# A change to a kernel

A Trainium2 kernel in Tile. Each change is traced through the code before it is run; then its result is given, and at the end why.

## The inputs

From the reference program:

~~~python
kernel_name = 'mk_adj_preln_d4_adj_512_17d222'
~~~

The reference program's inputs, by name, type and shape:

~~~text
x: float32 [128, 64, 512]
adj: float32 [128, 64, 64]
nodemask: float32 [128, 64]
L0_gnn_Wqk: float32 [512, 1024]
L0_gnn_Wv: float32 [512, 512]
L1_gnn_Wq_w: float32 [512, 512]
L1_gnn_Wq_b: float32 [512]
L1_gnn_Wk_w: float32 [512, 512]
L1_gnn_Wk_b: float32 [512]
L1_gnn_Wv_w: float32 [512, 512]
L1_gnn_Wv_b: float32 [512]
L2_gnn_Wq: float32 [512, 512]
L2_gnn_bq: float32 [512]
L2_gnn_Wk: float32 [512, 512]
L2_gnn_bk: float32 [512]
L2_gnn_Wv: float32 [512, 512]
L2_gnn_bv: float32 [512]
L2_gnn_Wo: float32 [512, 512]
L2_gnn_bo: float32 [512]
L3_gnn_Wv: float32 [512, 512]
L3_gnn_bv: float32 [512]
L3_gnn_aw: float32 [1024, 1]
L3_gnn_ab: float32 [1]
L3_gnn_Wk: float32 [3, 512, 512]
L3_gnn_bk: float32 [3, 512]
~~~

## The kernel

This version passes the check below.

~~~python
from contextlib import ExitStack
import concourse.bass as bass
import concourse.tile as tile
from concourse import mybir
from concourse.masks import make_identity
from concourse._compat import with_exitstack
FP = mybir.dt.float32
FR = mybir.dt.float32r
AF = mybir.ActivationFunctionType
ALU = mybir.AluOpType
AX = mybir.AxisListType
P = 128
N = 64
D = 512
K = D // P
HP = 4
TT = 4
T = TT * P
Q, B32 = 4, 32
X_PAIRS = 5
PS_MM = 5
EPS = 1e-5
class Split:
    def __init__(self, hi, lo):
        self.hi, self.lo = hi, lo
    def __getitem__(self, i):
        return Split(self.hi[i], self.lo[i])
@with_exitstack
def kernel_body(ctx: ExitStack, tc: tile.TileContext, a: dict, out: bass.AP):
    nc = tc.nc
    x_d, adj_d, adjT_d, mask_d = a["x"], a["adj"], a["adjT"], a["nodemask"]
    n_tok = x_d.shape[0]
    n_blk = n_tok // T
    const = ctx.enter_context(tc.tile_pool(name="const", bufs=1))
    wpool = ctx.enter_context(tc.tile_pool(name="weights", bufs=1))
    big = ctx.enter_context(tc.tile_pool(name="big", bufs=2))
    med = ctx.enter_context(tc.tile_pool(name="med", bufs=2))
    small = ctx.enter_context(tc.tile_pool(name="small", bufs=2))
    dram = ctx.enter_context(tc.tile_pool(name="dram", bufs=1, space=bass.MemoryType.DRAM))
    ps_mm = ctx.enter_context(tc.tile_pool(name="ps_mm", bufs=PS_MM, space=bass.MemoryType.PSUM))
    ps_sc = ctx.enter_context(tc.tile_pool(name="ps_sc", bufs=8 - PS_MM, space=bass.MemoryType.PSUM))
    def psum(name: str, shape=None):
        return ps_mm.tile(shape or [P, D], FP, tag="mm", name=name)
    def matmul3(ps, u, v, start: bool, stop: bool):
        nc.tensor.matmul(ps, u.hi, v.hi, start=start, stop=False)
        nc.tensor.matmul(ps, u.hi, v.lo, start=False, stop=False)
        nc.tensor.matmul(ps, u.lo, v.hi, start=False, stop=stop)
    def split_into(s, src):
        nc.scalar.copy(s.hi, src)
        nc.vector.tensor_tensor(s.lo, src, s.hi.bitcast(FP), ALU.subtract)
    def split_tile(pool, shape, tag: str, name: str, **kw):
        return Split(
            pool.tile(shape, FR, tag=f"{tag}h", name=f"{name}h", **kw),
            pool.tile(shape, FR, tag=f"{tag}l", name=f"{name}l", **kw),
        )
    xs = {}
    def load_x(l: int, i: int):
        x = big.tile([P, 2, D], FP, tag="x", name=f"x{l}_{i}", bufs=X_PAIRS)
        nc.sync.dma_start(x, x_pair(x_d, i) if l == 0 else xs[l, i])
        return x
    def x_pair(d, i: int):
        return d[2 * i * P : 2 * (i + 1) * P, :].rearrange("(t p) d -> p t d", p=P)
    def load_adj(l: int, b: int):
        d = adj_d if l in (0, 2) else adjT_d
        t = med.tile([P, TT, N], FP, tag="adj", name=f"adj{l}_{b}", bufs=3)
        nc.sync.dma_start(t, d[b * T : (b + 1) * T, :].rearrange("(t p) j -> p t j", p=P))
        return t
    n_raw = [0]
    def raw(name: str, k: int):
        n_raw[0] += 1
        w = wpool.tile([P, D], FP, tag="raw", name=f"raw{n_raw[0]}_{name}_{k}", bufs=3)
        nc.sync.dma_start(w, a[name][k * P : (k + 1) * P, :])
        return w
    def weight_slot(slot: int, name: str):
        return split_tile(wpool, [P, K, D], f"w{slot}", f"w_{name}")
    def weight(slot: int, name: str):
        w = weight_slot(slot, name)
        for k in range(K):
            split_into(w[:, k, :], raw(name, k))
        return w
    def column(name: str):
        c = const.tile([P, K], FP, tag=name, name=name)
        nc.sync.dma_start(c, a[name])
        return c
    def row(slot: int, name: str, src=None):
        r = const.tile([P, D], FP, tag=f"row{slot}", name=f"row_{name}")
        nc.sync.dma_start(r, (a[name] if src is None else src).to_broadcast([P, D]))
        return r
    def raw_pair(slot: int, u: str, v: str):
        w = split_tile(wpool, [P, K, D], f"w{slot}", f"raw_{u}_")
        pair = w.hi.bitcast(FP), w.lo.bitcast(FP)
        for k in range(K):
            for t, name in zip(pair, (u, v)):
                nc.sync.dma_start(t[:, k, :], a[name][k * P : (k + 1) * P, :])
        return pair
    def product_weight(slot: int, u, v, name: str):
        w = weight_slot(slot, name)
        pm = [psum(f"pw_{name}_{m}") for m in range(K)]
        for k in range(K):
            for m in range(K):
                nc.tensor.matmul(
                    pm[m], u[:, k, m * P : (m + 1) * P], v[:, k, :],
                    start=(k == 0), stop=(k == K - 1),
                )
        for m in range(K):
            split_into(w[:, m, :], pm[m])
        return w
    def spread(c, name: str):
        s = med.tile([P, K, P], FP, tag="h", name=f"spread_{name}")
        nc.vector.tensor_copy(s, c.unsqueeze(2).to_broadcast([P, K, P]))
        return s
    def rows_of(cs, w, name: str):
        ss = [spread(c, f"{name}{i}") for i, c in enumerate(cs)]
        ps = [psum(f"row_{name}{i}") for i in range(len(cs))]
        for k in range(K):
            wk = raw(w, k) if isinstance(w, str) else w[:, k, :]
            for s, p in zip(ss, ps):
                nc.tensor.matmul(p, s[:, k, :], wk, start=(k == 0), stop=(k == K - 1))
        return ps
    ident = const.tile([P, P], FP, tag="ident", name="ident")
    make_identity(nc, ident)
    ones_bd = const.tile([P, P], FP, tag="ones_bd", name="ones_bd")
    nc.gpsimd.memset(ones_bd, 0.0)
    for g in range(2):
        h = slice(g * N, (g + 1) * N)
        nc.vector.memset(ones_bd[h, h], 1.0)
    neghalf = const.tile([P, 2], FP, tag="neghalf", name="neghalf")
    nc.gpsimd.memset(neghalf, -0.5)
    bds = []
    for i in range(1):
        s = split_tile(const, [P, TT, P], f"bd{i}", f"bd{i}")
        nc.gpsimd.memset(s.hi.bitcast(FP), 0.0)
        nc.gpsimd.memset(s.lo.bitcast(FP), 0.0)
        bds.append(s)
    pbds = []
    for i in range(1):
        e = const.tile([P, HP, 2, P], FP, tag=f"pbd{i}", name=f"pbd{i}")
        nc.gpsimd.memset(e, 0.0)
        pbds.append(e)
    turn = {"bd": 0, "pbd": 0}
    def next_of(kind: str, buffers):
        turn[kind] += 1
        return buffers[turn[kind] % len(buffers)]
    dot_rows, add_rows = {}, {}
    class Block:
        pass
    dots = {}
    hqs = {}
    def normalise(l: int, i: int, x):
        n = f"{l}_{i}"
        stats = small.tile([P, 2, 6], FP, tag="stats", name=f"stats_{n}", bufs=2)
        mv = small.tile([P, 2, 2], FP, tag="mv", name=f"mv_{n}", bufs=2)
        for t in range(2):
            nc.vector.bn_stats(stats[:, t, :], x[:, t, :])
            nc.vector.bn_aggr(mv[:, t, :], stats[:, t, :])
        ve = small.tile([P, 2], FP, tag="ve", name=f"ve_{n}", bufs=2)
        nc.vector.tensor_scalar(ve, mv[:, :, 1], EPS, None, ALU.add)
        rstd = small.tile([P, 2], FP, tag="rstd", name=f"rstd_{n}", bufs=2)
        nc.gpsimd.tensor_tensor(rstd, ve, neghalf, ALU.pow)
        nmr = small.tile([P, 2], FP, tag="nmr", name=f"nmr_{n}", bufs=2)
        nc.vector.scalar_tensor_tensor(nmr, mv[:, :, 0], -1.0, rstd, ALU.mult, ALU.mult)
        if i == 0 and l in dot_rows:
            dots[l] = const.tile([P, 2, n_tok // P], FP, tag="dots", name=f"dots{l}")
        hq = med.tile([P, 2, D], FP, tag="hq", name=f"hq_{n}", bufs=2)
        for t in range(2):
            h = med.tile([P, D], FP, tag="h", name=f"h_{n}_{t}", bufs=2)
            nc.scalar.activation(
                h, x[:, t, :], AF.Relu, bias=nmr[:, t : t + 1], scale=rstd[:, t : t + 1]
            )
            for j, r in enumerate(dot_rows.get(l, ())):
                nc.vector.tensor_tensor_reduce(
                    hq[:, t, :], h, r, 1.0, 0.0, ALU.mult, ALU.add,
                    accum_out=dots[l][:, j, 2 * i + t : 2 * i + t + 1],
                )
            nc.vector.transpose(
                hq[:, t, :].rearrange("p (r k c) -> p r k c", r=Q, k=K),
                h.rearrange("p (k r f) -> p r k f", k=K, r=Q),
            )
        b, j = i // 2, i % 2
        if j == 0:
            hqs[l, b] = dram.tile(
                [TT, Q, B32, Q, D // Q], FP, tag=f"hq{l}_{b}", name=f"hq{l}_{b}"
            )
        nc.sync.dma_start(
            hqs[l, b][2 * j : 2 * j + 2].rearrange("t q f r c -> (q f) t (r c)"), hq
        )
    def tile_of(x, t: int):
        return x[t // 2][:, t % 2, :]
    finished = []
    def finish(l: int, b: int, t: int, x):
        if l == 3:
            nc.sync.dma_start(out[(b * TT + t) * P : (b * TT + t + 1) * P, :], tile_of(x, t))
        elif t % 2:
            finished.append((l, (b * TT + t) // 2, x[t // 2]))
    def flush():
        while finished:
            prepare_next(*finished.pop(0))
    def prepare_next(l: int, i: int, x):
        normalise(l + 1, i, x)
        if l + 1 in add_rows:
            r = add_rows[l + 1].unsqueeze(1).to_broadcast([P, 2, D])
            nc.gpsimd.tensor_tensor(x, x, r, ALU.add)
        xs[l + 1, i] = dram.tile([P, 2, D], FP, tag=f"xs{l + 1}_{i}", name=f"xs{l + 1}_{i}")
        nc.sync.dma_start(xs[l + 1, i], x)
    def load_block(l: int, b: int, queue=nc.scalar):
        s = Block()
        n = f"{l}_{b}"
        s.l, s.b, s.n = l, b, n
        hf = big.tile([P, K * T], FP, tag="hTf", name=f"hTf_{n}", bufs=2)
        hf4 = hf.rearrange("p (a c) -> p a c", a=TT * Q)
        for r in range(Q):
            queue.dma_start(
                hf4[r * B32 : (r + 1) * B32],
                hqs[l, b][:, :, :, r, :].rearrange("t q f c -> f (t q) c"),
            )
        s.hTf = hf.rearrange("p (t q k c) -> p t q k c", t=TT, q=Q, k=K)
        return s
    def load_rest(s, x=None):
        l, b = s.l, s.b
        s.adj = load_adj(l, b)
        if l == 0:
            mrow = med.tile([P, TT, N], FP, tag="mrow", name=f"mrow_{b}", bufs=1)
            m = mask_d[2 * TT * b : 2 * TT * (b + 1), :].rearrange("(t g) j -> g t j", g=2)
            for g in range(2):
                nc.sync.dma_start(
                    mrow[g * N : (g + 1) * N], m[g : g + 1].to_broadcast([N, TT, N])
                )
            nc.vector.tensor_tensor(s.adj, s.adj, mrow, ALU.mult)
        s.x = x or [load_x(l, 2 * b + j) for j in range(2)]
    def split_block(s):
        hT = s.hT = split_tile(big, [P, K, T], "hT", f"hT_{s.n}")
        for t in range(TT):
            src = s.hTf[:, t].rearrange("p q k c -> p k q c")
            c = slice(t * P, (t + 1) * P)
            hi, lo = (
                y[:, :, c].rearrange("p k (q c) -> p k q c", q=Q) for y in (hT.hi, hT.lo)
            )
            split_into(Split(hi, lo), src)
    def feature_major(tag: str, name: str):
        y = big.tile([P, K * T], FP, tag=tag, name=f"{tag}_{name}", bufs=1)
        return y.rearrange("p (k t) -> p k t", k=K)
    def project_m(hT, w, m: int, name: str):
        pm = psum(f"pm_{name}_{m}")
        for k in range(K):
            matmul3(pm, w[:, k, m * P : (m + 1) * P], hT[:, k, :], k == 0, k == K - 1)
        return pm
    def project_T(y, hT, w, bias, m: int, name: str):
        pm = project_m(hT, w, m, name)
        if bias is None:
            nc.scalar.copy(y[:, m, :], pm)
        else:
            nc.scalar.activation(y[:, m, :], pm, AF.Identity, bias=bias[:, m : m + 1])
    def project(hT, w, t: int, name: str, stop: bool = True):
        pm = psum(f"pm_{name}_{t}")
        for k in range(K):
            matmul3(pm, hT[:, k, t * P : (t + 1) * P], w[:, k, :], k == 0, stop and k == K - 1)
        return pm
    def products(uT, vT, name: str):
        ps = ps_sc.tile([P, TT, N], FP, tag="sc", name=f"sc_{name}")
        for t in range(TT):
            for k in range(K):
                for g in range(2):
                    c = slice(t * P + g * N, t * P + (g + 1) * N)
                    nc.tensor.matmul(
                        ps[g * N : (g + 1) * N, t, :].rearrange("p (q c) -> p q c", c=B32),
                        uT[:, k, c], vT[:, t, 2 * g : 2 * g + 2, k, :],
                        start=(k == 0), stop=(k == K - 1),
                    )
        return ps
    def normalised_bd(e, eps: float, name: str):
        den = ps_sc.tile([P, TT * N], FP, tag="sc", name=f"den_{name}")
        nc.tensor.matmul(den, ones_bd, e.rearrange("p t i -> p (t i)"), start=True, stop=True)
        r = small.tile([P, TT, N], FP, tag="r", name=f"r_{name}", bufs=2)
        rf = r.rearrange("p t i -> p (t i)")
        if eps:
            nc.vector.tensor_scalar(rf, den, eps, None, ALU.add)
            nc.vector.reciprocal(rf, rf)
        else:
            nc.vector.reciprocal(rf, den)
        nc.vector.tensor_tensor(r, e, r, ALU.mult)
        bd = next_of("bd", bds)
        for g in range(2):
            h = slice(g * N, (g + 1) * N)
            split_into(bd[h, :, h], r[h])
        return bd
    LATE = 9
    def layer0(s, w, hook, fill):
        b, x, hT = s.b, s.x, s.hT
        hook(0)
        uT = feature_major("uT", s.n)
        for m in range(K):
            project_T(uT, hT, w["m"], None, m, f"u_{s.n}")
        sc = products(uT, s.hTf, s.n)
        hook(1)
        sa = small.tile([P, TT, N], FP, tag="e", name=f"sa_{b}")
        nc.vector.tensor_tensor(sa, sc, s.adj, ALU.mult)
        wt = small.tile([P, TT], FP, tag="w", name=f"w_{b}")
        nc.vector.tensor_reduce(wt, sa, AX.X, ALU.add)
        nc.vector.tensor_tensor(wt, wt, mcol[:, b * TT : (b + 1) * TT], ALU.mult)
        pv = [project(hT, w["v"], t, f"v0_{b}") for t in (0, 1)]
        wT = ps_sc.tile([TT, 2, N], FP, tag="sc", name=f"wT_{b}")
        nc.tensor.transpose(wT.rearrange("t g i -> t (g i)"), wt, ident)
        mx = small.tile([TT, 2], FP, tag="mx0", name=f"mx0_{b}")
        nc.vector.tensor_reduce(mx, wT, AX.X, ALU.max)
        ex = small.tile([TT, 2, N], FP, tag="ex", name=f"ex_{b}", bufs=1)
        nc.vector.tensor_tensor(ex, wT, mx.unsqueeze(2).to_broadcast([TT, 2, N]), ALU.subtract)
        nc.scalar.activation(ex, ex, AF.Exp)
        tot = small.tile([TT, 2], FP, tag="tot", name=f"tot_{b}")
        nc.vector.tensor_reduce(tot, ex, AX.X, ALU.add)
        nc.vector.reciprocal(tot, tot)
        nc.vector.tensor_tensor(ex, ex, tot.unsqueeze(2).to_broadcast([TT, 2, N]), ALU.mult)
        pv += [project(hT, w["v"], t, f"v0_{b}") for t in (2, 3)]
        pa = ps_sc.tile([P, TT], FP, tag="sc", name=f"pa_{b}")
        nc.tensor.transpose(pa, ex.rearrange("t g i -> t (g i)"), ident[:TT, :TT])
        att = small.tile([P, TT], FP, tag="att", name=f"att_{b}")
        nc.vector.tensor_copy(att, pa)
        for t in range(TT):
            nc.vector.scalar_tensor_tensor(
                tile_of(x, t), pv[t], att[:, t : t + 1], tile_of(x, t), ALU.mult, ALU.add
            )
        hook(LATE)
        for t in range(TT):
            finish(0, b, t, x)
        return []
    def layer1(s, w, hook, fill):
        b, x, hT = s.b, s.x, s.hT
        hook(0)
        uT = feature_major("uT", s.n)
        for m in range(K):
            project_T(uT, hT, w["m"], w["mb"], m, f"u_{s.n}")
            fill()
        sc = products(uT, s.hTf, s.n)
        hook(1)
        e = small.tile([P, TT, N], FP, tag="e", name=f"e1_{b}")
        cj = small.tile([P, TT], FP, tag="w", name=f"cj_{b}")
        nc.vector.tensor_scalar(cj, dots[1][:, 0, b * TT : (b + 1) * TT], w["c"], None, ALU.add)
        nc.vector.tensor_tensor(e, sc, cj.unsqueeze(2).to_broadcast([P, TT, N]), ALU.add)
        nc.scalar.activation(e, e, AF.Exp)
        nc.vector.tensor_tensor(e, e, s.adj, ALU.mult)
        vs = {}
        def values(t: int):
            v = vs[t] = split_tile(med, [P, D], "v", f"v1_{b}_{t}", bufs=4)
            split_into(v, project(hT, w["v"], t, f"v1_{b}"))
        def output(t: int):
            po = psum(f"po1_{b}_{t}")
            matmul3(po, bd[:, t, :], vs[t], True, True)
            nc.vector.tensor_tensor(tile_of(x, t), po, tile_of(x, t), ALU.add)
            finish(1, b, t, x)
        values(0)
        values(1)
        bd = normalised_bd(e, 0.0, f"1_{b}")
        values(2)
        values(3)
        hook(2)
        hook(LATE)
        output(0)
        output(1)
        return [lambda: output(2), lambda: output(3)]
    def layer2(s, w, hook, fill):
        b, x, hT = s.b, s.x, s.hT
        hook(0)
        qT = feature_major("uT", s.n)
        es = med.tile([P, TT, HP, 2, N], FP, tag="e2", name=f"e2_{b}", bufs=1)
        vs = []
        def q(c: int):
            project_T(qT, hT, w["q"], b2q, c, f"q_{s.n}")
        def k(c: int):
            pm = project_m(hT, w["k"], c, f"k_{s.n}")
            for par in range(2):
                h = slice(par * N, (par + 1) * N)
                nc.scalar.activation(
                    kbds[c % 2][h, :, :, h], pm[h].rearrange("p (t g j) -> p t g j", t=TT, g=2),
                    AF.Identity, bias=b2k[h, c : c + 1],
                )
        def scores(c: int):
            ss = ps_sc.tile([P, TT, 2, N], FP, tag="sc", name=f"s2_{b}_{c}")
            for t in range(TT):
                for g in range(2):
                    nc.tensor.matmul(
                        ss[g * N : (g + 1) * N, t].rearrange("p q j -> p (q j)"),
                        qT[:, c, t * P + g * N : t * P + (g + 1) * N], kbds[c % 2][:, t, g, :],
                        start=True, stop=True,
                    )
            e = es[:, :, c]
            nc.vector.tensor_tensor(
                e, ss, s.adj.unsqueeze(2).to_broadcast([P, TT, 2, N]), ALU.mult
            )
            mx = small.tile([P, TT, 2], FP, tag="mx2", name=f"mx2_{b}_{c}", bufs=2)
            nc.vector.tensor_reduce(mx, e, AX.X, ALU.max)
            nc.vector.tensor_tensor(
                e, e, mx.unsqueeze(3).to_broadcast([P, TT, 2, N]), ALU.subtract
            )
            nc.scalar.activation(e, e, AF.Exp, scale=0.25)
            r = small.tile([P, TT, 2], FP, tag="r2", name=f"r2_{b}_{c}", bufs=2)
            nc.vector.tensor_reduce(r, e, AX.X, ALU.add)
            nc.vector.reciprocal(r, r)
            nc.vector.tensor_tensor(e, e, r.unsqueeze(3).to_broadcast([P, TT, 2, N]), ALU.mult)
        def values(t: int):
            pv = project(hT, w["v"], t, f"v2_{b}")
            v = med.tile([P, D], FR, tag="vh", name=f"v2_{b}_{t}", bufs=4).bitcast(FP)
            nc.scalar.copy(v, pv)
            vs.append(v)
        pqs, pbs = {}, {}
        def transposed(t: int):
            pq = med.tile([P, D], FR, tag="vl", name=f"pq_{b}_{t}", bufs=4).bitcast(FP)
            pq = pq.rearrange("p (h m i) -> p h m i", h=2, i=B32)
            nc.vector.transpose(pq, es[:, t].rearrange("p c q (h k) -> p h (c q) k", h=2))
            pqs[t] = pq
        def moved(t: int):
            pq = pqs[t]
            pb = pbs[t] = next_of("pbd", pbds)
            pbv = pb.rearrange("p c q (g h i) -> p g h (c q) i", g=2, h=2)
            for g in range(2):
                for kh in range(2):
                    for qh in range(2):
                        src, dst = (g * N + h * B32 for h in (qh, kh))
                        nc.vector.tensor_copy(
                            pbv[dst : dst + B32, g, qh], pq[src : src + B32, kh]
                        )
        cT = {}
        def context(t: int):
            pc = psum(f"pc_{b}_{t}", [P, HP, P])
            for c in range(HP):
                for par in range(2):
                    f = (2 * c + par) * N
                    nc.tensor.matmul(
                        pc[par * N : (par + 1) * N, c, :],
                        vs[t][:, f : f + N], pbs[t][:, c, par, :],
                        start=True, stop=True,
                    )
            cT[t] = split_tile(med, [P, K, P], "v", f"cT_{b}_{t}", bufs=4)
            split_into(cT[t], pc)
        def output(t: int):
            po = psum(f"o2_{b}_{t}")
            for k in range(K):
                matmul3(po, cT[t][:, k, :], w["o"][:, k, :], k == 0, k == K - 1)
            nc.vector.tensor_tensor(tile_of(x, t), po, tile_of(x, t), ALU.add)
            finish(2, b, t, x)
        def part1():
            context(1)
            moved(2)
            transposed(3)
            output(0)
        def part2():
            context(2)
            moved(3)
            output(1)
        def part3():
            context(3)
            output(2)
        q(0)
        fill()
        k(0)
        fill()
        q(1)
        fill()
        scores(0)
        k(1)
        fill()
        q(2)
        scores(1)
        hook(1)
        k(2)
        q(3)
        scores(2)
        k(3)
        values(0)
        scores(3)
        hook(2)
        values(1)
        values(2)
        transposed(0)
        moved(0)
        transposed(1)
        values(3)
        hook(3)
        hook(LATE)
        context(0)
        moved(1)
        transposed(2)
        return [part1, part2, part3, lambda: output(3)]
    def layer3(s, w, hook, fill):
        b, x, hT = s.b, s.x, s.hT
        y = {}
        def step(i: int, t: int, bd):
            pm = project(hT, w[i], t, f"y{i}_{b}", stop=(i == 2))
            if i < 2:
                matmul3(pm, bd[:, t, :], y[t], False, True)
            if i:
                y[t] = split_tile(med, [P, D], "v", f"y{i}_{b}_{t}", bufs=4)
                split_into(y[t], pm)
            else:
                o = med.tile([P, D], FP, tag="h", name=f"o3_{b}_{t}")
                nc.vector.tensor_tensor(o, pm, w["bs"], ALU.add)
                nc.vector.scalar_tensor_tensor(
                    tile_of(x, t), o, 0.0, tile_of(x, t), ALU.max, ALU.add
                )
                finish(3, b, t, x)
        pi = ps_sc.tile([P, TT, P], FP, tag="sc", name=f"pi_{b}")
        for t in range(TT):
            nc.tensor.transpose(
                pi[:, t, :], dots[3][:, 1, b * TT + t : b * TT + t + 1].to_broadcast([P, P]), ident
            )
        sj = small.tile([P, TT], FP, tag="w", name=f"sj_{b}")
        nc.vector.tensor_scalar(sj, dots[3][:, 0, b * TT : (b + 1) * TT], w["c"], None, ALU.add)
        z = small.tile([P, TT, N], FP, tag="e", name=f"z_{b}")
        for g in range(2):
            h = slice(g * N, (g + 1) * N)
            nc.vector.tensor_tensor(
                z[h], pi[h, :, h], sj[h].unsqueeze(2).to_broadcast([N, TT, N]), ALU.add
            )
        e = small.tile([P, TT, N], FP, tag="e", name=f"e3_{b}")
        nc.vector.scalar_tensor_tensor(e, z, 0.2, z, ALU.mult, ALU.max)
        nc.scalar.activation(e, e, AF.Exp)
        nc.vector.tensor_tensor(e, e, s.adj, ALU.mult)
        if b == 0:
            for i in range(TT):
                fill()
        step(2, 0, None)
        fill()
        step(2, 1, None)
        fill()
        hook(0)
        bd = normalised_bd(e, 1e-12, f"3_{b}")
        step(2, 2, None)
        step(2, 3, None)
        hook(LATE)
        step(1, 0, bd)
        step(1, 1, bd)
        step(0, 0, bd)
        step(1, 2, bd)
        step(0, 1, bd)
        step(1, 3, bd)
        return [lambda: step(0, 2, bd), lambda: step(0, 3, bd)]
    first = {}
    w1 = {}
    def weights1_raw():
        w1["k"], w1["q"] = raw_pair(3, "L1_Wk", "L1_Wq")
    def weights1_rows():
        bq = w1["bq"] = column("L1_bq")
        r1 = const.tile([P, D], FP, tag="row0", name="r1")
        nc.vector.tensor_copy(r1, rows_of([bq], w1["k"], "r1")[0])
        dot_rows[1] = [r1]
        add_rows[1] = row(1, "L1_bv")
    def weights1():
        bq, bk, wq = w1["bq"], column("L1_bk"), w1["q"]
        w1["m"] = product_weight(2, w1["k"], wq, "m1")
        pb = ps_sc.tile([P, K], FP, tag="sc", name="pmb")
        for m in range(K):
            for k in range(K):
                nc.tensor.matmul(
                    pb[:, m : m + 1], wq[:, k, m * P : (m + 1) * P], bk[:, k : k + 1],
                    start=(k == 0), stop=(k == K - 1),
                )
        mb = w1["mb"] = const.tile([P, K], FP, tag="mb", name="mb")
        nc.vector.tensor_copy(mb, pb)
        s = spread(bq, "bq")
        pc = ps_sc.tile([P, 1], FP, tag="sc", name="pc1")
        for k in range(K):
            nc.tensor.matmul(pc, s[:, k, :], bk[:, k : k + 1], start=(k == 0), stop=(k == K - 1))
        c = w1["c"] = const.tile([P, 1], FP, tag="c1", name="c1")
        nc.vector.tensor_copy(c, pc)
        w1["v"] = weight(3, "L1_Wv")
    w2 = {}
    kbds = []
    def zero_kbds():
        z = big.tile([P, K * T], FP, tag="hTf", name="kbds", bufs=2)
        nc.gpsimd.memset(z, 0.0)
        kbds.extend(z.rearrange("p (i t g j) -> i p t g j", i=2, t=TT, g=2))
    def weights2_qk():
        w2["q"], w2["k"] = weight(0, "L2_Wq"), weight(1, "L2_Wk")
    def weights2_add():
        r = row(2, "L2_bo")
        nc.vector.tensor_tensor(r, rows_of([column("L2_bv")], "L2_Wo", "bo")[0], r, ALU.add)
        add_rows[2] = r
    w3 = {}
    def weights3_rows():
        aw = const.tile([P, 2, K], FP, tag="aw", name="aw")
        nc.sync.dma_start(aw, a["L3_aw"])
        bv = column("L3_bv")
        ab = const.tile([P, 1], FP, tag="ab", name="ab")
        nc.sync.dma_start(ab, a["L3_ab"].to_broadcast([P, 1]))
        dot_rows[3] = []
        for i, pu in enumerate(rows_of([aw[:, 0, :], aw[:, 1, :]], "L3_WvT", "u")):
            u = const.tile([P, D], FP, tag=f"row{i}", name=f"u{i}")
            nc.vector.tensor_copy(u, pu)
            dot_rows[3].append(u)
        s = spread(bv, "bv3")
        pc = ps_sc.tile([P, 2], FP, tag="sc", name="pc3")
        for k in range(K):
            nc.tensor.matmul(pc, s[:, k, :], aw[:, :, k], start=(k == 0), stop=(k == K - 1))
        cc = const.tile([P, 2], FP, tag="cc", name="cc")
        nc.vector.tensor_copy(cc, pc)
        c = w3["c"] = const.tile([P, 1], FP, tag="c3", name="c3")
        nc.vector.tensor_tensor(c, cc[:, 0:1], cc[:, 1:2], ALU.add)
        nc.vector.tensor_tensor(c, c, ab, ALU.add)
        bs = w3["bs"] = row(2, "L3_bk", a["L3_bk"][0:1, :])
        for i in range(1, 3):
            bi = med.tile([P, D], FP, tag="h", name=f"bk{i}")
            nc.sync.dma_start(bi, a["L3_bk"][i : i + 1, :].to_broadcast([P, D]))
            nc.gpsimd.tensor_tensor(bs, bs, bi, ALU.add)
    def normalise_input(b: int):
        x = med.tile([P, TT, D], FP, tag="e2", name=f"xi_{b}", bufs=1)
        for j in range(2):
            nc.sync.dma_start(x[:, 2 * j : 2 * j + 2, :], x_pair(x_d, 2 * b + j))
        for j in range(2):
            normalise(0, 2 * b + j, x[:, 2 * j : 2 * j + 2, :])
    x0 = [load_x(0, j) for j in range(2)]
    raw0 = raw_pair(2, "L0_WqT", "L0_WkT")
    for j in range(2):
        normalise(0, j, x0[j])
    s = load_block(0, 0, nc.sync)
    split_block(s)
    w0 = {"m": product_weight(0, *raw0, "m0")}
    load_rest(s, x0)
    w0["v"] = weight(1, "L0_Wv")
    mcol = const.tile([P, n_tok // P], FP, tag="mcol", name="mcol")
    nc.sync.dma_start(mcol, a["maskcol"])
    nc.vector.tensor_scalar(mcol, mcol, float(D) ** -0.5, None, ALU.mult)
    normalise_input(1)
    b2q, b2k = column("L2_bq"), column("L2_bk")
    layers = (layer0, layer1, layer2, layer3)
    w = (w0, w1, w2, w3)
    def put(d, key, slot, name):
        def f():
            d[key] = weight(slot, name)
        return f
    last = n_blk - 1
    hooks = {
        (0, 0, 1): [weights1_raw],
        (0, 1, 1): [weights1_rows, weights1],
        (0, last - 1, 1): [weights2_add],
        (1, 1, 1): [weights2_qk],
        (2, 1, 1): [weights3_rows],
        (1, last, 1): [put(w2, "v", 2, "L2_Wv")],
        (2, 0, 0): [zero_kbds],
        (1, last, 2): [put(w2, "o", 3, "L2_Wo")],
        (2, last, 2): [put(w3, 2, 0, "L3_Wk2"), put(w3, 1, 1, "L3_Wk1")],
        (2, last, 3): [put(w3, 0, 2, "L3_Wk0")],
    }
    left = []
    def fill():
        if left:
            left.pop(0)()
    for l in range(4):
        for b in range(n_blk):
            nxt = []
            def hook(i: int):
                for f in hooks.get((l, b, i), ()):
                    f()
                if (l, b) == (3, last):
                    return
                if i == 0:
                    nl, nb = (l, b + 1) if b < last else (l + 1, 0)
                    nxt.append(load_block(nl, nb, nc.sync if (nl, nb) == (0, 1) else nc.scalar))
                    load_rest(nxt[0])
                elif i == LATE:
                    split_block(nxt[0])
                    if l == 0 and b + 2 < n_blk:
                        normalise_input(b + 2)
                    flush()
            rest = layers[l](s, w[l], hook, fill)
            assert not left
            left.extend(rest)
            s = nxt[0] if nxt else None
    while left:
        fill()
def _laid_out(i):
    def column(b):
        return b.reshape(K, P).T
    x = i["x"]
    g, n, d = x.shape
    return {
        "x": x.reshape(g * n, d),
        "adj": i["adj"].reshape(g * n, n),
        "adjT": i["adj"].transpose(0, 2, 1).reshape(g * n, n),
        "nodemask": i["nodemask"],
        "maskcol": i["nodemask"].reshape(g * n // P, P).T,
        "L0_WqT": i["L0_gnn_Wqk"][:, :D].T,
        "L0_WkT": i["L0_gnn_Wqk"][:, D:].T,
        "L0_Wv": i["L0_gnn_Wv"],
        "L1_Wq": i["L1_gnn_Wq_w"],
        "L1_Wk": i["L1_gnn_Wk_w"],
        "L1_Wv": i["L1_gnn_Wv_w"].T,
        "L1_bq": column(i["L1_gnn_Wq_b"]),
        "L1_bk": column(i["L1_gnn_Wk_b"]),
        "L1_bv": i["L1_gnn_Wv_b"].reshape(1, D),
        "L2_Wq": i["L2_gnn_Wq"].T,
        "L2_Wk": i["L2_gnn_Wk"].T,
        "L2_Wv": i["L2_gnn_Wv"].T,
        "L2_Wo": i["L2_gnn_Wo"].T,
        "L2_bq": column(i["L2_gnn_bq"]),
        "L2_bk": column(i["L2_gnn_bk"]),
        "L2_bv": column(i["L2_gnn_bv"]),
        "L2_bo": i["L2_gnn_bo"].reshape(1, D),
        "L3_WvT": i["L3_gnn_Wv"].T,
        "L3_bv": column(i["L3_gnn_bv"]),
        "L3_aw": i["L3_gnn_aw"].reshape(2, K, P).transpose(2, 0, 1),
        "L3_ab": i["L3_gnn_ab"].reshape(1, 1),
        "L3_Wk0": i["L3_gnn_Wk"][0],
        "L3_Wk1": i["L3_gnn_Wk"][1],
        "L3_Wk2": i["L3_gnn_Wk"][2],
        "L3_bk": i["L3_gnn_bk"],
    }
def kernel(**inputs):
    import numpy as _np
    import concourse.bacc as _bacc
    import concourse.tile as _tile
    from concourse import mybir as _mybir
    from concourse.bass_utils import run_bass_kernel_spmd as _run
    nc = _bacc.Bacc("TRN2", target_bir_lowering=False, num_devices=1)
    arrays, args = {}, {}
    for name, v in _laid_out({k: _np.asarray(v) for k, v in inputs.items()}).items():
        v = _np.ascontiguousarray(v)
        arrays[f"in_{name}_dram"] = v
        args[name] = nc.dram_tensor(
            f"in_{name}_dram", v.shape, _mybir.dt.from_np(v.dtype), kind="ExternalInput"
        ).ap()
    shape = inputs["x"].shape
    out = nc.dram_tensor("out_0_dram", (shape[0] * shape[1], shape[2]), FP, kind="ExternalOutput").ap()
    with _tile.TileContext(nc) as tc:
        kernel_body(tc, args, out)
    r = _run(nc, [arrays], core_ids=[0])
    return r.results[0]["out_0_dram"].reshape(shape)
~~~

## The check

Each version is built for the chip and then run in the instruction-level simulator with its race detector on. The run must end, and the outputs must be finite and agree with the reference within bounds. A version can fail by a data race, a semaphore race, a deadlock, NaN or inf, wrong values, a read of memory that it has not written, or a refusal by the build. The simulator fills memory that was never written with NaN and refuses most reads of bytes that still belong to an earlier tile. Tile gives a tile its slot at its first write; tiles of one tag take their slots in the order in which the code first writes them, while other ready work may be reordered; a deadlock over slots is found when the kernel is built.

## Change 1, to the kernel above

~~~diff
--- before.py
+++ after.py
@@ -55,7 +55,10 @@
         )
     xs = {}
     def load_x(l: int, i: int):
-        x = big.tile([P, 2, D], FP, tag="x", name=f"x{l}_{i}", bufs=X_PAIRS)
+        if l == 0 and i % (X_PAIRS + 2) >= X_PAIRS:
+            x = med.tile([P, 2, D], FP, tag="e2", name=f"x{l}_{i}", bufs=2)
+        else:
+            x = big.tile([P, 2, D], FP, tag="x", name=f"x{l}_{i}", bufs=X_PAIRS)
         nc.sync.dma_start(x, x_pair(x_d, i) if l == 0 else xs[l, i])
         return x
     def x_pair(d, i: int):
@@ -215,7 +218,7 @@
             )
         s.hTf = hf.rearrange("p (t q k c) -> p t q k c", t=TT, q=Q, k=K)
         return s
-    def load_rest(s, x=None):
+    def load_rest(s):
         l, b = s.l, s.b
         s.adj = load_adj(l, b)
         if l == 0:
@@ -226,7 +229,7 @@
                     mrow[g * N : (g + 1) * N], m[g : g + 1].to_broadcast([N, TT, N])
                 )
             nc.vector.tensor_tensor(s.adj, s.adj, mrow, ALU.mult)
-        s.x = x or [load_x(l, 2 * b + j) for j in range(2)]
+        s.x = inputs.pop(b) if l == 0 else [load_x(l, 2 * b + j) for j in range(2)]
     def split_block(s):
         hT = s.hT = split_tile(big, [P, K, T], "hT", f"hT_{s.n}")
         for t in range(TT):
@@ -360,7 +363,9 @@
         b, x, hT = s.b, s.x, s.hT
         hook(0)
         qT = feature_major("uT", s.n)
-        es = med.tile([P, TT, HP, 2, N], FP, tag="e2", name=f"e2_{b}", bufs=1)
+        es = [
+            med.tile([P, TT, 2, 2, N], FP, tag="e2", name=f"e2_{b}_{i}", bufs=2) for i in range(2)
+        ]
         vs = []
         def q(c: int):
             project_T(qT, hT, w["q"], b2q, c, f"q_{s.n}")
@@ -381,7 +386,7 @@
                         qT[:, c, t * P + g * N : t * P + (g + 1) * N], kbds[c % 2][:, t, g, :],
                         start=True, stop=True,
                     )
-            e = es[:, :, c]
+            e = es[c // 2][:, :, c % 2]
             nc.vector.tensor_tensor(
                 e, ss, s.adj.unsqueeze(2).to_broadcast([P, TT, 2, N]), ALU.mult
             )
@@ -404,7 +409,11 @@
         def transposed(t: int):
             pq = med.tile([P, D], FR, tag="vl", name=f"pq_{b}_{t}", bufs=4).bitcast(FP)
             pq = pq.rearrange("p (h m i) -> p h m i", h=2, i=B32)
-            nc.vector.transpose(pq, es[:, t].rearrange("p c q (h k) -> p h (c q) k", h=2))
+            for i in range(2):
+                nc.vector.transpose(
+                    pq[:, :, 4 * i : 4 * i + 4],
+                    es[i][:, t].rearrange("p c q (h k) -> p h (c q) k", h=2),
+                )
             pqs[t] = pq
         def moved(t: int):
             pq = pqs[t]
@@ -599,20 +608,19 @@
             bi = med.tile([P, D], FP, tag="h", name=f"bk{i}")
             nc.sync.dma_start(bi, a["L3_bk"][i : i + 1, :].to_broadcast([P, D]))
             nc.gpsimd.tensor_tensor(bs, bs, bi, ALU.add)
+    inputs = {}
     def normalise_input(b: int):
-        x = med.tile([P, TT, D], FP, tag="e2", name=f"xi_{b}", bufs=1)
+        if b not in inputs:
+            inputs[b] = [load_x(0, 2 * b + j) for j in range(2)]
         for j in range(2):
-            nc.sync.dma_start(x[:, 2 * j : 2 * j + 2, :], x_pair(x_d, 2 * b + j))
-        for j in range(2):
-            normalise(0, 2 * b + j, x[:, 2 * j : 2 * j + 2, :])
-    x0 = [load_x(0, j) for j in range(2)]
+            normalise(0, 2 * b + j, inputs[b][j])
+    inputs[0] = [load_x(0, j) for j in range(2)]
     raw0 = raw_pair(2, "L0_WqT", "L0_WkT")
-    for j in range(2):
-        normalise(0, j, x0[j])
+    normalise_input(0)
     s = load_block(0, 0, nc.sync)
     split_block(s)
     w0 = {"m": product_weight(0, *raw0, "m0")}
-    load_rest(s, x0)
+    load_rest(s)
     w0["v"] = weight(1, "L0_Wv")
     mcol = const.tile([P, n_tok // P], FP, tag="mcol", name="mcol")
     nc.sync.dma_start(mcol, a["maskcol"])
@@ -656,9 +664,9 @@
                     load_rest(nxt[0])
                 elif i == LATE:
                     split_block(nxt[0])
+                    flush()
                     if l == 0 and b + 2 < n_blk:
                         normalise_input(b + 2)
-                    flush()
             rest = layers[l](s, w[l], hook, fill)
             assert not left
             left.extend(rest)
~~~

### Trace

1. The hunks in order.
 - `load_x`: layer 0 pairs with `i % 7` of 5 or 6 go to `med` tag `e2`, bufs 2, `[P,2,D]`. The rest stay on `x` with 5 slots.
 - `load_rest`: loses its `x` argument; layer 0 takes `inputs.pop(b)`.
 - `layer2`: `es` becomes two `[P,TT,2,2,N]` tiles on `e2`.
 - `scores`: `e = es[c // 2][:, :, c % 2]`.
 - `transposed`: two transposes, each into four of the eight `m` groups of `pq`.
 - `normalise_input`: loads via `load_x` and keeps the tiles in `inputs`; the start-up code follows.
 - The LATE branch: `flush()` now comes before `normalise_input(b + 2)`.

2. Space. The old `e2` was one slot: `[P,4,512]` fp32 = 8192 bytes, and the old `es` was 4·4·2·64·4 = 8192 bytes. The new `e2` has two slots, of 2·512·4 = 4096 bytes for an x pair and 4·2·2·64·4 = 4096 for a half `es`. That totals 8192, so there is no growth.

3. Names. `load_rest` and `normalise_input` read `inputs`, assigned as `inputs = {}` in `kernel_body` before either runs. `inputs[0]` is filled at start-up, and `normalise_input(0)` finds it and only normalises. `load_rest(s)` pops 0. `normalise_input(1)` runs before the layer loop, and `hook(0)` of (0,0) pops 1. LATE of (0,0) fills 2 and `hook(0)` of (0,1) pops 2. LATE of (0,last-2) fills `last`, popped at `hook(0)` of (0,last-1). At `hook(0)` of (0,last) the next layer is 1, so the xs branch is taken. Every pop has its key.

4. Is x still the raw input when it is normalised? `normalise` only reads x (`bn_stats`, the Relu activation). The residual write `scalar_tensor_tensor(tile_of(x, t), pv[t], ...)` is in `layer0` of the owning block, later in the code, and Tile orders that write after the reads. One load now serves both uses with the same bytes.

5. Do the slots suffice in layer 0? A pair of block b is last used in `prepare_next` (add, then store to `xs`), reached by the flush at LATE of block b+1, since `finish` runs after `hook(LATE)`.
 - Start: pairs 0,1,2,3 take four `x` slots.
 - LATE (0,0): the flush is empty; pair 4 takes the fifth `x` slot and pair 5 an `e2` slot.
 - LATE (0,1): the flush retires 0 and 1; pair 6 takes the second `e2` slot, and pair 7 the slot of 0.
 - LATE (0,2): retires 2,3; 8 and 9 take the slots of 1 and 2.
 - LATE (0,3): retires 4,5; 10 and 11 take those of 3 and 4.
 - LATE (0,4): retires 6,7; 12 and 13 take `e2`, freed by 5 and 6.
 - LATE (0,5): retires 8,9; 14 and 15 take slots of 7 and 8.
 In general six consecutive pairs live at once over a cycle of seven, so no residue repeats. All users of the old holder precede the new load in the code, thanks to the flush moving first.

6. Would the wait on a slot close a cycle? The load of pair 7 needs the add and store of pair 0. These need `dot_rows[1]` and `add_rows[1]`, made at hook (0,1,1), earlier than LATE of (0,1). Nothing in `prepare_next` of block b-1 needs block b+2. The small tags (`h`, `hq`, `stats`) are now first written by the flush and then by `normalise_input`, the code's new order, and the flush's inputs come from the finished block. No cycle arises here.

7. The layer boundary. At `hook(0)` of (0,last), `load_x(1,0)` and `load_x(1,1)` join up to four live layer 0 pairs. The worst case, all four on `x`, asks for six of five slots. The missing slot comes from block last-1, flushed at LATE of the same block. That flush depends on `finish` of block last-1 and not on `x1_1`, and no later `x` tile must precede it. The load therefore waits while other ready work goes on. After that, layer 1 at (1,0) has block last (2), its own block (2) and two new loads: again six, the extra freed by LATE of (1,0), which does not read the late pair. That closes too. `xs[1,0]` exists from LATE of (0,1), for a last block beyond that, and this ordering of `xs` is not altered.

8. Does `e2` pass cleanly to layer 2? Layer 0 pairs on `e2` are retired at latest by the flush in (1,0). The first `es` write is `scores(0)` of (2,0), a whole layer later, and Tile orders it after the store to `xs`.

9. Two half tiles across blocks of layer 2. `scores(0)` first writes half 0 and `scores(2)` first writes half 1, in creation order. The last reader of both is `transposed(3)`, in `part1`. `part1` is the first entry of `left`, and the next block pops it at the `fill()` after `q(0)`, before its `scores(0)`. The release precedes the new writer in code. `transposed(2)` stands at the end of the block. `part1` itself reads `pbs` and `vs` of the old block only. No slot is waited for by its own reader.

10. Are the indices of `scores` right? For c = 0,1,2,3 the views are `es[0][:,:,0]`, `es[0][:,:,1]`, `es[1][:,:,0]`, `es[1][:,:,1]`, each `[P,4,2,64]`, matching `ss` and the broadcasts.

11. Are the transposes equal to the single one? `pq` is `[P, h=2, m=8, i=32]`, with 512 = 2·8·32. The old source put `(c q)` at m = 2c+q. Half i holds c = 2i, 2i+1, whose `(c q)` runs 0..3, so m = 4i..4i+3, exactly `4 * i : 4 * i + 4`. Source view: h step 32, m step 64 (c step 128 and q step 64 merge), k step 1. Destination: h step 256, m step 32, i step 1. Both have shape `[P,2,4,32]`, and every 32-column block lies within one (h, m). The Trainium skill says the Vector transpose works in independent 32×32 blocks, so dividing the blocks between two instructions changes no value. The destination is no longer one contiguous run, but innermost runs remain 32 elements. It is fp32 in SBUF at aligned starts, with three free dims; the source had strided free dims already. Together the two write all 512 columns, so `moved` reads nothing unwritten.

12. Neighbours. `moved(t)` reads `pq` after two Vector writers; both are tracked on the same tile. The removed second DMA of x takes no other wait with it, since the tile tracks the remaining one. PSUM use and the matmul flags are untouched.

13. Weighing. No fault was found. The riskiest new access is pair 2b+5's load into a slot whose previous holder still awaits its residual store; the moved `flush()` ahead of `normalise_input(b + 2)` closes it. The second is the split transpose with a gapped destination, closed by `pq[:, :, 4 * i : 4 * i + 4]` keeping whole 32-wide blocks. The forecast is that this version will pass.

Verdict before the run: it passes the check (chance of passing: 89 in 100).

### Result

The version passed the check.

## Why change 1 passed

A near version deadlocked:

~~~text
DeadlockException: Deadlock detected!
Tile x0_7_793 (needed by I-794, InstDMACopy from kernel.py::62) is waiting for a slot of tag 'x' of pool 'big' (bufs=5); all of that tag's slots are held by x0_0_95, x0_1_97, x0_2_222, x0_3_224, x0_4_468.
Tile x0_12_1641 (needed by I-1642, InstDMACopy from kernel.py::62) is waiting for a slot of tag 'e2' of pool 'med' (bufs=2); all of that tag's slots are held by x0_5_470, x0_6_791.
Tile row_L3_bk_9671 (needed by I-9672, InstDMACopy from kernel.py::90) is waiting for a slot of tag 'row2' of pool 'const' (bufs=1); all of that tag's slots are held by row_L2_bo_4385.
[cut]
~~~

From that version to this one:

~~~diff
--- before.py
+++ after.py
@@ -665,7 +665,7 @@
                 elif i == LATE:
                     split_block(nxt[0])
+                    flush()
                     if l == 0 and b + 2 < n_blk:
                         normalise_input(b + 2)
-                    flush()
             rest = layers[l](s, w[l], hook, fill)
             assert not left
~~~

The easiest place to break was LATE of block 1. `normalise_input(3)` loads pair 7 there (7 % 7 = 0, so tag `x`) while the five `x` slots hold pairs 0 to 4. Pair 0 is last used by `prepare_next`: `normalise(l + 1, i, x)`, the add into `x`, and the store to `xs`. `flush()` issues that work, and it now stands before `normalise_input(b + 2)`, so pair 0 can be released before pair 7 is asked for.

The near version had the two calls the other way round. Its message shows exactly this state: `x0_7` waits for a slot of `x` held by `x0_0` through `x0_4`. The printed part of the message, which is cut, does not name the other half of the cycle. Likely it is the shared tags of `normalise` (`stats`, `mv`, `h`, `hq`). By the checker's rule, tiles of one tag are first written in code order, so pair 0's layer 1 normalisation would have to follow pair 7's layer 0 one, which needs the load. The waits of `x0_12` and `row_L3_bk` are likely consequences.

The original kernel could normalise before the flush because `xi` had its own `e2` tile and `x` was loaded again separately. The rule comes from the checker's statement, the waiting tiles from the message.

On a chip. No chip run of this version is shown, and a pass in the simulator leaves that open.

The trace in hindsight. The forecast was right. Steps 5 and 6 decided it: step 5 runs the slots (six live pairs on a cycle of seven, recounted: blocks b, b+1 and b+2 after the flush), and step 6 names the `normalise` tags, "first written by the flush and then by `normalise_input`".

Step 9 has one false phrase: "`part1` itself reads `pbs` and `vs` of the old block only". It also reads `es` and `pqs` (`transposed(3)`, `moved(2)`), and `cT`, `w["o"]` and `x` (`output(0)`). The ordering conclusion still stands.

The pass settles, for the build, the simulator and the block count of the run, step 7's layer boundary and step 11's split transpose. Step 7's worst case of six demands on five slots did arise at that boundary: 128·64 rows over 512 make 16 blocks, and the last four layer 0 pairs, 28 to 31 (`i % 7` of 0 to 3), are all on `x`.

To carry over. When a change makes a tile live from an early prefetch to a late write-back, check that the work which releases the old holder does not depend on the load that needs its slot, and does not come, in first-write-ordered tags that it shares, after work that needs that load.
